# A change to a kernel

A Trainium2 kernel in raw Bass. Each change is traced through the code before it is run; then its result is given, and at the end why.

## The inputs

From the reference program:

~~~python
kernel_name = 'mk_conv_attn_hybrid_d2_conv_nchw512_r4_bd6749'
~~~

The reference program's inputs, by name, type and shape:

~~~text
x: float32 [8, 128, 56, 56]
L0_conv_qkv_w: float32 [384, 128]
L0_conv_rpb: float32 [16, 13, 13]
L0_conv_proj_w: float32 [128, 128]
L0_conv_proj_b: float32 [128]
L1_attn_Wq: float32 [128, 128]
L1_attn_bq: float32 [128]
L1_attn_Wk: float32 [128, 128]
L1_attn_bk: float32 [128]
L1_attn_Wv: float32 [128, 128]
L1_attn_bv: float32 [128]
L1_attn_Wo: float32 [128, 128]
L1_attn_bo: float32 [128]
L1_ffn_qidx: int32 [128, 128]
L1_ffn_scales: float32 [1024]
L1_ffn_W: float32 [128, 128]
~~~

## The kernel

This version passes the check below. Parts that the changes do not touch are left out, as marked.

~~~python
import collections
from contextlib import ExitStack
import numpy as np
import concourse.bass as bass
from concourse import mybir
F32 = mybir.dt.float32
BF16 = mybir.dt.bfloat16
I32 = mybir.dt.int32
ALU = mybir.AluOpType
ACT = mybir.ActivationFunctionType
AX = mybir.AxisListType
P = 128
SIDE = 56
TOK = SIDE * SIDE
BLK = 448
NBLK = TOK // BLK
KSZ = 7
NHEADS = 16
NDIM = P // NHEADS
QI, QJ = 2, 4
WI, WJ = QI + KSZ - 1, QJ + KSZ - 1
KEYS = WI * WJ
UNITS = SIDE // QJ
STRIPS = SIDE // QI
PADJ = KSZ // 2
WIDE = SIDE + 2 * PADJ
VROW = SIDE * 2
MASKED = -1.0e30
ROW_TYPES = [0, 1, 2, 3, 4, 5, STRIPS - 2, STRIPS - 1]
# ... lines 30 to 32 left out
GH = 4
# ... lines 34 to 37 left out
K_PARTS = [0, 0, 0, 1, 1, 2]
ROWS = len(Q_PARTS) * ADIM
ROWSM = ROWS + 3
AUNITS = GROUPS * NBLK
ST_BANKS, MAX_BANK, MAX_BANKS, SUM_BANK, SIDE_BANK = 3, 3, 3, 6, 7
QT = 32
QTILES = GH * BLK // P
MAXES = QTILES * NBLK
MAX_CHUNKS = 21
def max_steps(c):
# ... lines 48 to 56 stand in the diff
PERIOD, FIRST_STRIP = 9, 39
PIECES = [(0, 5), (5, 10), (10, UNITS)]
BLOCK_STRIPS = STRIPS // NBLK
BLOCK_ROWS = BLK // SIDE
# ... lines 61 to 67 stand in the diff
        if attention:
            self.tails(attention)
        if attention in ("first", "middle", "last"):
# ... lines 71 to 84 left out
            self.fix(14, 1, "copy_x", 1)
# ... lines 86 to 94 stand in the diff
            t = k * CHUNKS
# ... lines 96 to 107 left out
    def fix(self, t, sub, task, i):
        if task in SIDE_READER:
            assert (t, sub) not in self.taken, (t, sub, task, self.taken[t, sub])
            self.taken[t, sub] = (task, i)
        self.at[t, sub].append((task, i))
    def place(self, t, task, i):
        sub = 0
        while (t, sub) in self.taken:
            t, sub = t + sub, 1 - sub
        self.fix(t, sub, task, i)
        return t
    def front(self):
# ... lines 120 to 147 left out
        for j in range(NBLK):
# ... lines 149 to 164 left out
            t = self.place(t + 1, "v2", j)
# ... lines 166 to 178 stand in the diff
    c[:, 2 * P:3 * P] = (p[:, None] // 4 == p[None, :] // 4) / 4.0
# ... lines 180 to 186 stand in the diff
def row_type(strip):
    return strip if strip < 2 else 2 + (strip - 2) % 4 if strip < STRIPS - 2 else strip - STRIPS + len(ROW_TYPES)
def ring_runs(rows):
    runs = []
    for row in rows:
        if runs and row % WI == runs[-1][1] + runs[-1][2]:
# ... lines 193 to 198 stand in the diff
    return range(row if strip == 0 else max(row, window_row(strip - 1) + WI), row + WI)
def windows_loaded(strip):
    return sum(len(new_rows(n)) for n in range(strip % 2, strip + 1, 2))
def first_key(i):
    return min(max(i - KSZ // 2, 0), SIDE - KSZ)
def hybrid_block(nc, images, x, consts, qkv_wT, rpb, proj_wT, proj_b, Wq, bq, Wk, bk, Wv, bv, Wo, bo,
                 qidx, scales, WT, out):
    vT_dram = nc.dram_tensor("vT_padded", (SIDE * WIDE, P), F32, kind="Internal").ap()
    q_dram = nc.dram_tensor("q_dram", (images, 3, P, TOK), BF16, kind="Internal").ap()
    k_dram = nc.dram_tensor("k_dram", (images, 3, P, TOK), BF16, kind="Internal").ap()
# ... lines 209 to 211 left out
    with ExitStack() as ctx:
        def sb(name, shape, dt=F32):
            return ctx.enter_context(nc.sbuf_tensor(name, shape, dt))
        def sem(name):
            return ctx.enter_context(nc.semaphore(name))
        C = sb("C", [P, consts.shape[1]])
        ident, mean_w = C[:, 0:P], C[:, P:2 * P]
        group_w, pick_sum = C[:, 2 * P:3 * P], C[:, 3 * P:4 * P]
        head_mask = C[:, 4 * P:4 * P + GH]
        eps5 = C[:, 4 * P + GH:4 * P + GH + 1]
        own_head = C[:, 4 * P + GH + 1:4 * P + GH + 1 + NHEADS]
        W_qkv = sb("W_qkv", [P, 3 * P])
# ... lines 224 to 226 left out
        W_ffn = sb("W_ffn", [P, P])
        bias_cols = sb("bias_cols", [P, 4])
        bv_rows = sb("bv_rows", [P, P])
        nat_bias = sb("nat_bias", [P, len(ROW_TYPES), 3, KEYS])
        X = sb("X", [P, TOK])
        KP = sb("KP", [P, GROUPS, GH, TOK], BF16)
# ... lines 233 to 239 stand in the diff
        tail = sb("tail", [P, 2, BLK])
        normed = sb("normed", [P, BLK])
        X2 = sb("X2", [P, TOK])
        stats = sb("stats", [P, NBLK, 6])
# ... lines 244 to 246 left out
        KR = sb("KR", [P, WI, WIDE])
        Qn = sb("Qn", [P, 2, BLK])
        QB = sb("QB", [P, UNITS, P])
        SC = sb("SC", [P, 2, UNITS, KEYS])
        VTs = SC[:, 1, :, :].rearrange("p u k -> p (u k)")[:, 0:4 * P].rearrange("p (c e) -> p c e", c=4)
        HS = sb("HS", [P, UNITS, KEYS // 2])
        NM = sb("NM", [P, 16])
        SUMS = sb("SUMS", [P, 2, 16])
        PT = sb("PT", [P, UNITS, P])
        VP = sb("VP", [P, UNITS, P])
        PVM = sb("PVM", [P, GH, UNITS, QI * QJ])
        On = sb("On", [P, 2, BLK])
        XL, SQ, SD = sb("XL", [P, BLK]), sb("SQ", [P, BLK]), sb("SD", [P, BLK])
# ... lines 260 to 274 stand in the diff
        x_in, stats_in, gn_cols, gn_in, gn_mean_read, gn_chain = (
            sem("x_in"), sem("stats_in"), sem("gn_cols"), sem("gn_in"), sem("gn_mean_read"), sem("gn_chain"))
# ... lines 277 to 279 left out
        q1_in, q1_read, queries_in = sem("q1_in"), sem("q1_read"), sem("queries_in")
        keys_rolled = sem("keys_rolled")
        scores_in, biased, max_in, shifted, exps = (
            sem("scores_in"), sem("biased"), sem("max_in"), sem("shifted"), sem("exps"))
        sum_halved, paired = sem("sum_halved"), sem("paired")
        summed, inverted, normalised = sem("summed"), sem("inverted"), sem("normalised")
        turned, turned_read = sem("turned"), sem("turned_read")
# ... lines 287 to 294 left out
        keys_in = [sem("keys_in0"), sem("keys_in1")]
        heads_in = [sem("heads_in0"), sem("heads_in1")]
        queries_of_unit, x_moved, y_out = sem("queries_of_unit"), sem("x_moved"), sem("y_out")
        max_scores, max_read, row_max_in, max_turned = (
            sem("max_scores"), sem("max_read"), sem("row_max_in"), sem("max_turned"))
# ... lines 300 to 308 left out
        def wait(eng, s, value):
            if not isinstance(value, int) or value > 0:
                eng.wait_ge(s, value)
        def apart(eng):
            eng.sem_inc(paced, 1)
        def of(b, ahead, per, at):
            return b * per + (ahead * per + at)
# ... lines 316 to 322 left out
            return of(b, 0, NBLK, -1 if k == 0 else max(k - 1 - NBLK, 0))
# ... lines 324 to 329 stand in the diff
            before = [m for m in range(k - AUNITS, k) if Q_SLOTS[m % AUNITS] == Q_SLOTS[k % AUNITS]]
            return before[-1]
        def side_read(b, ahead, task, i):
# ... lines 333 to 366 left out
            if task == "var3":
# ... lines 368 to 373 stand in the diff
        plans = {name: Plan(name in ("first", "middle"), name) for name in ("first", "middle", "last", "after")}
# ... lines 375 to 386 left out
        def _(sp):
            def arrived(s, value):
                wait(sp, s, value)
                if not isinstance(value, int):
                    apart(sp)
            def load(dst, src):
                sp.dma_start(dst, src).then_inc(weights_in, 16)
            cut = (NBLK - 1) * BLK
# ... lines 395 to 402 stand in the diff
            load(W_v[:, :], Wv)
# ... lines 404 to 409 left out
            sp.wait_ge(setup_dve, 1)
            for g in range(GROUPS):
# ... lines 412 to 450 stand in the diff
                        arrived(pv_in, of(b, ahead, STRIPS, 0))
# ... lines 452 to 473 left out
                def store_v2(j):
# ... lines 475 to 478 left out
                    for g in range(GROUPS):
# ... lines 480 to 484 left out
                        sp.dma_start(dst[rows, c + half:c + half + 1, :],
                                     VS[rows, half:half + 1, heads, :].rearrange("p c h e -> p c (h e)")
# ... lines 487 to 492 stand in the diff
                        src = image_of(k_dram, b, ahead)[:, m, 0:GH * ADIM, j * BLK:(j + 1) * BLK] \
# ... lines 494 to 539 left out
                def do(task, i):
                    if task == "store_v1":
                        store_v1(i)
                    elif task == "load_windows":
                        load_windows(i)
                    elif task == "store_k":
                        store_parts(k_dram, k_parts, k_split, k_out, i)
                    elif task == "store_q":
                        store_parts(q_dram, q_parts, q_split, q_out, i)
                    elif task == "store_v2":
                        store_v2(i)
                    elif task == "load_k0":
                        load_k0(i)
                    elif task == "load_k1":
                        load_k1(i)
                    elif task == "load_v":
                        load_v(i)
                    elif task == "load_q":
                        load_q(i)
                    elif task == "send_shift":
                        send_shift(i)
                    elif task == "copy_x":
                        copy_x(i)
                    elif task == "load_x":
                        load_x(i)
                    elif task == "store_out":
                        store_out(i)
                return do
            do = side(0, 0)
            for t in range(ALONE_SLOTS):
                for sub in range(2):
                    for task, i in alone.at[t, sub]:
                        do(task, i)
# ... lines 573 to 581 stand in the diff
                    for sub in range(2):
# ... lines 583 to 585 left out
            sp.wait_ge(y_out, images * (16 * NBLK))
# ... lines 587 to 603 stand in the diff
                    if len(rows):
# ... lines 605 to 611 left out
                    for n, (row, slot, m) in enumerate(runs):
                        ins = G.tensor_copy(KR[:, slot:slot + m, PADJ:PADJ + SIDE], k_img[:, row % (2 * WI):row % (2 * WI) + m, :])
                        if n == len(runs) - 1:
                            ins.then_inc(keys_rolled, 1)
                def spread_queries(s):
# ... lines 617 to 622 stand in the diff
                        src = Qn[:, s // BLOCK_STRIPS % 2, at:at + SIDE].rearrange("p (u o j) -> p u o j", o=1, j=QJ) \
# ... lines 624 to 633 left out
                def gather(s):
# ... lines 635 to 643 left out
                    G.tensor_tensor(o, v[:, 0, :, :, :], v[:, 1, :, :, :], ALU.add).then_inc(out_strip, 1)
# ... lines 645 to 655 stand in the diff
                    wait(pool, stored, of(b, ahead, 16 * NBLK, 16 * j))
# ... lines 657 to 684 left out
                def do(task, i):
                    if task == "roll_keys":
                        roll_keys(i)
                    elif task == "spread_queries":
                        spread_queries(i)
                    elif task == "halve_sum":
                        halve_sum(i)
                    elif task == "gather":
                        gather(i)
                    elif task == "subtract":
                        subtract(i)
                    elif task == "normalise":
                        normalise(i)
                    elif task == "split_k":
                        split(k_full, k_parts, k2_read, k_split, k_out, q_split, i)
                    elif task == "split_q":
                        split(q_full, q_parts, q2_read, q_split, q_out, k_split, i)
                    elif task == "split_max":
                        split_max(i)
                    elif task == "normalise_unit":
                        normalise_unit(i)
# ... lines 706 to 718 left out
            each_image(pool, image)
# ... lines 720 to 736 stand in the diff
                def gn_var(bank):
# ... lines 738 to 754 left out
                def scores(s, p, bank):
                    pe.wait_ge(queries_in, of(b, ahead, STRIPS, s + 1))
# ... lines 757 to 762 stand in the diff
                            ins = mm(PS[r, bank, (u - u0) * KEYS:(u - u0 + 1) * KEYS], QB[:, u, r],
                                     KR[:, :, u * QJ:u * QJ + WJ], start=True, stop=True, tile_position=(0, 32 * g))
                    ins.then_inc(scores_in, 1)
                def turn(s, c, bank):
                    pe.wait_ge(normalised, of(b, ahead, STRIPS, s + 1))
# ... lines 768 to 774 stand in the diff
                    pe.wait_ge(windows_in[s % 2], of(b, ahead, 16 * windows_loaded(STRIPS - 2 + s % 2), 16 * windows_loaded(s)))
                    apart(pe)
                    for u in range(UNITS):
                        for g in range(4):
                            ins = mm(PS[32 * g:32 * g + 32, bank, 32 * u:32 * u + 32],
                                     VP[0:KPAD, u, 32 * g:32 * g + 32], PT[0:KPAD, u, 32 * g:32 * g + 32],
# ... lines 781 to 786 stand in the diff
                    pe.wait_ge(x2_in, of(b, ahead, NBLK, j + 1))
                    across(bank, mean_w, blk(X2, j)).then_inc(mean2_in, 1)
# ... lines 789 to 823 left out
                def do(task, i, bank):
# ... lines 825 to 860 left out
                    elif task == "ffn":
# ... lines 862 to 870 stand in the diff
                    ins = mm(PS[at:at + QT, bank, 0:BLK], QP[0:ROWS, Q_SLOTS[k % AUNITS], t:t + QT],
                             KP[0:ROWS, g, t // BLK, j * BLK:(j + 1) * BLK], start=True, stop=True,
                             tile_position=(0, at))
                ins.then_inc(max_scores, 1)
            def max_bank(k, m):
                return MAX_BANK + (k % AUNITS * MAXES + m) % MAX_BANKS
            def score_for_max(b, k, m):
                if m == 0:
# ... lines 879 to 881 left out
                    if k == NBLK:
                        pe.wait_ge(keys_in[1], of(b, 0, 96, 96))
# ... lines 884 to 890 stand in the diff
                    pe.wait_ge(*side_read(0, 0, *alone.order[n - 8]))
# ... lines 892 to 909 stand in the diff
                do = side(b, 1)
# ... lines 911 to 977 left out
# ... lines 978 to 985 stand in the diff
# ... lines 986 to 998 left out
                def q1(j, bank):
# ... lines 1000 to 1002 left out
                    S.activation(Qn[:, j % 2, :], PS[:, bank, 0:BLK], ACT.Copy,
# ... lines 1004 to 1010 stand in the diff
                    wait(act, pv_in, of(b, ahead, STRIPS, s))
# ... lines 1012 to 1026 left out
                def var2(j, bank):
                    act.wait_ge(var2_in, of(b, ahead, NBLK, j + 1))
                    wait(act, normed2, of(b, ahead, NBLK, j))
                    S.activation(SD[:, :], PS[:, bank, 0:BLK], ACT.Ln, bias=eps5).then_inc(log2, 1)
# ... lines 1031 to 1036 stand in the diff
                                 bias=bias_cols[:, 2:3]).then_inc(k2_read, 1)
# ... lines 1038 to 1061 left out
                def do(task, i, bank):
                    if task == "gn_var":
                        gn_var(bank)
                    elif task == "v1":
                        v1(i, bank)
                    elif task == "q1":
                        q1(i, bank)
                    elif task == "exponentials":
                        exponentials(i)
                    elif task == "turn":
                        turn(i // 4, i % 4, bank)
                    elif task == "values":
                        values(i, bank)
                    elif task == "square2":
                        square2(i)
                    elif task == "var2":
                        var2(i, bank)
                    elif task == "k2":
                        k2(i, bank)
                    elif task == "q2":
                        q2(i, bank)
                    elif task == "negate_max":
                        negate_max(i)
                    elif task == "invert":
                        invert(i)
                    elif task == "square3":
                        square3(i)
                    elif task == "var3":
                        var3(i)
# ... lines 1091 to 1129 left out
        @block.vector
# ... lines 1131 to 1162 stand in the diff
                    apart(dve)
# ... lines 1164 to 1185 left out
                def k1(j, bank):
                    dve.wait_ge(k1_in, of(b, ahead, NBLK, j + 1))
                    wait(dve, keys_rolled, of(b, ahead, STRIPS, max(4 * j - 5, 0)))
# ... lines 1189 to 1217 stand in the diff
                def mean2(j, bank):
# ... lines 1219 to 1257 left out
                def do(task, i, bank):
# ... lines 1259 to 1288 left out
                    elif task == "scale3":
# ... lines 1290 to 1295 stand in the diff
                for sub in range(2):
                    for task, i in alone.at[t, sub]:
                        do(task, i, alone_bank(task, i) if task in SIDE_READER else None)
            def take_max(b, k, m):
# ... lines 1300 to 1319 stand in the diff
                def beside(t, sub):
# ... lines 1321 to 1361 left out
~~~

## The check

Each version is built for the chip and then run in the instruction-level simulator with its race detector on. The run must end, and the outputs must be finite and agree with the reference within bounds. A version can fail by a data race, a semaphore race, a deadlock, NaN or inf, wrong values, a read of memory that it has not written, or a refusal by the build. The simulator fills memory that was never written with NaN and refuses most reads of bytes that still belong to an earlier tile.

## Change 1, to the kernel above

~~~diff
--- before.py
+++ after.py
@@ -48,9 +48,8 @@
     at = (c - MAX_CHUNKS) % CHUNKS
     return range(-(-MAXES * at // CHUNKS), -(-MAXES * (at + 1) // CHUNKS))
 FIRST_STEPS = max_steps(0).start
-MAX_PIECES = [(0, 2), (2, 4), (4, NBLK)]
 def max_step(m):
-    return m // NBLK, m % NBLK
+    return m % QTILES, m // QTILES
 VE = ADIM + 1
 VCOLS = GH * VE
 Q_SLOTS = [0, 1, 2, 0, 1, 2, 0, 1, 2, 3, 0, 1, 2, 3]
@@ -61,7 +60,7 @@
 SIDE_READER = {"gn_mean": "dve", "gn_var": "act", "k1": "dve", "v1": "act", "q1": "act", "scores": "dve",
                "turn": "act", "values": "act", "proj": "dve", "mean2": "dve", "var2": "act", "k2": "act",
                "q2": "act", "v2": "dve", "spread": "act", "project": "dve", "mean3": "dve", "var3": "act",
-               "ffn": "dve", "turn_max": "act"}
+               "ffn": "dve", "turn_max": "act", "first_max": "dve", "combine": "dve"}
 class Plan:
     def __init__(self, front, attention):
         self.at, self.taken = collections.defaultdict(list), {}
@@ -86,9 +85,12 @@
             if attention != "last":
                 self.fix(4, 1, "load_x", 0)
                 self.fix(17, 1, "load_x", 1)
-        if front:
+        if front and attention:
             self.front()
+        elif front:
+            self.front_alone()
         self.order = [self.taken[key] for key in sorted(self.taken)]
+        self.maxima = [i for task, i in self.order if task == "first_max"]
     def tails(self, attention):
         units = {"first": range(1, AUNITS), "after": range(1)}.get(attention, range(AUNITS))
         for k in units:
@@ -166,13 +168,78 @@
             self.fix(t + 1, 1, "store_v2", j)
             self.fix(t + 4, 0, "store_q", j)
         self.fix(t + 5, 1, "load_v", 0)
+    def front_alone(self):
+        for j in range(NBLK):
+            self.fix(j, 0, "stats", j)
+        self.fix(NBLK, 0, "gn_sums", 0)
+        self.place(8, "gn_mean", 0)
+        self.place(9, "gn_var", 0)
+        for j in range(NBLK):
+            self.fix(10 + j, 1, "norm", j)
+            self.fix(10 + j, 1, "fill_table", j)
+            t = self.place(11 + j, "v1", j)
+            self.fix(t + 1, 1, "store_v1", j)
+        self.fix(10 + NBLK, 1, "fill_table", NBLK)
+        self.fix(10 + NBLK, 1, "close_table", 0)
+        start, period = 24, 10
+        at = [start + period * s for s in range(STRIPS + 2)]
+        for s in range(STRIPS):
+            t = at[s]
+            for n in range(3):
+                self.fix(t + n, 0, "scores", 3 * s + n)
+            self.fix(t + 3, 0, "maxima", s)
+            self.fix(t - 3, 1, "roll_keys", s)
+            self.fix(t - 2, 0, "spread_queries", s)
+            self.fix(t + 4, 0, "subtract", s)
+            self.fix(t + 6, 0, "exponentials", s)
+            self.fix(t + 13, 1, "sum_up", s)
+            self.fix(t + 14, 0, "invert_strip", s)
+            self.fix(t + 15, 0, "normalise", s)
+            for c in range(4):
+                self.fix(t + 23 + c, 0, "turn", 4 * s + c)
+            self.fix(t + 19, 0, "load_windows", s)
+            self.fix(t + 28, 0, "values", s)
+            self.fix(t + 31, 0, "gather", s)
+        for j in range(NBLK):
+            t = at[4 * j - 3] if j else 18
+            self.fix(t, 1, "norm", NBLK + j)
+            t = self.place(t + 1, "k1", j)
+            self.place(t, "q1", j)
+        for i in range(len(NF4) + 1):
+            self.fix(at[2] + 8 * i + 7, 1, "dequant", i)
+        self.place(at[2] + 8 * (len(NF4) + 1) + 7, "combine", 0)
+        for j in range(NBLK):
+            t = self.place(at[4 * j + 3] + 32, "proj", j)
+            t = self.place(t + 2, "mean2", j)
+            self.fix(t + 1, 0, "square2", j)
+            t = self.place(t + 2, "var2", j)
+            self.fix(t + 2, 0, "scale2", j)
+            t = self.place(t + 3, "k2", j)
+            self.fix(t + 1, 0, "split_k", j)
+            self.fix(t + 4, 0, "store_k", j)
+            self.fix(t + 7, 0, "load_k0", j)
+            u = self.place(t + 1, "q2", j)
+            self.fix(t + 4, 0, "split_q", j)
+            self.fix(t + 9, 0, "store_q", j)
+            if j < 2:
+                self.fix(t + 13, 0, "load_q", j)
+            u = self.place(u + 1, "v2", j)
+            self.fix(u + 1, 1, "store_v2", j)
+            tiles = [(0, j, q) for q in range(QTILES)]
+            if j in (2, 3):
+                first = (j - 2) * FIRST_STEPS // 2
+                tiles += [(1, *max_step(m)[::-1]) for m in range(first, first + FIRST_STEPS // 2)]
+            gap = (4 * period - 4) / len(tiles)
+            for n, (k, i, q) in enumerate(tiles):
+                self.place(t + 16 + int(gap * n), "first_max", (k, i, q))
+        self.fix(t + 15, 1, "load_v", 0)
 NF4 = [-1.0, -0.6961928009986877, -0.5250730514526367, -0.39491748809814453, -0.28444138169288635,
        -0.18477343022823334, -0.09105003625154495, 0.0, 0.07958029955625534, 0.16093020141124725,
        0.24611230194568634, 0.33791524171829224, 0.44070982933044434, 0.5626170039176941,
        0.7229568362236023, 1.0]
 NF4_BLOCK = 16
 def shape_constants():
-    c = np.zeros((P, 4 * P + GH + 1 + NHEADS), np.float32)
+    c = np.zeros((P, 2 + 4 * P + GH + 1 + NHEADS), np.float32)
     p = np.arange(P)
     c[:, 0:P] = np.eye(P)
     c[:, P:2 * P] = 1.0 / P
@@ -180,7 +247,9 @@
     c[:, 3 * P:4 * P] = p[:, None] == 32 * (p[None, :] // 32) + ADIM
     c[:, 4 * P:4 * P + GH] = (p[:, None] % 32) // NDIM == np.arange(GH)[None, :]
     c[:, 4 * P + GH] = 1e-5
-    c[:, 4 * P + GH + 1:] = p[:, None] // NDIM == np.arange(NHEADS)[None, :]
+    c[:, -2] = p % (QI * QJ) < QJ
+    c[:, -1] = p % (QI * QJ) >= QJ
+    c[:, 4 * P + GH + 1:4 * P + GH + 1 + NHEADS] = p[:, None] // NDIM == np.arange(NHEADS)[None, :]
     return c
 def window_row(strip):
     return min(max(QI * strip - KSZ // 2, 0), SIDE - WI)
@@ -193,6 +262,21 @@
             runs[-1][2] += 1
         else:
             runs.append([row, row % WI, 1])
+    return runs
+def table_runs(kind):
+    s = ROW_TYPES[kind]
+    runs = []
+    for w in range(WI):
+        row, ys = window_row(s) + w, []
+        for i in range(QI * s, QI * s + QI):
+            at = first_key(i) - window_row(s)
+            ys.append(first_key(i) - i + KSZ - 1 + w - at if at <= w < at + KSZ else 2 * KSZ - 1)
+        slot = row % WI
+        if runs and slot == runs[-1][0] + runs[-1][1] and all(
+                y == first + runs[-1][1] and y < 2 * KSZ - 1 for y, first in zip(ys, runs[-1][2])):
+            runs[-1][1] += 1
+        else:
+            runs.append([slot, 1, ys])
     return runs
 def new_rows(strip):
     row = window_row(strip)
@@ -233,7 +317,7 @@
         QP = sb("QP", [P, max(Q_SLOTS) + 1, GH * BLK], BF16)
         VA = sb("VA", [P, GROUPS, CHUNKS * VCOLS + 32])
         PB = [sb(f"PB{n}", [P, GH, BLK]) for n in range(2)]
-        block_max = sb("block_max", [P, QTILES, NBLK])
+        block_max = sb("block_max", [P, 2, QTILES, NBLK])
         row_max = sb("row_max", [P, QTILES])
         shift = sb("shift", [QTILES, 2, P])
         shift_parts = sb("shift_parts", [QTILES, 3, P], BF16)
@@ -260,15 +344,19 @@
         k_full, q_full, rest = sb("k_full", [P, BLK]), sb("q_full", [P, BLK]), sb("rest", [P, BLK])
         k_parts, q_parts = sb("k_parts", [P, 3, BLK], BF16), sb("q_parts", [P, 3, BLK], BF16)
         VS = sb("VS", [P, 4, GROUPS * GH, VE])
-        W_up, codes = PB[0][:, 0, 0:P], PB[0][:, 1, 0:P].bitcast(I32)
-        by_column = PB[1][:, :, :].rearrange("p h t -> p (h t)")[:, 0:3 * 13 * WJ]
+        W_up = QP[:, max(Q_SLOTS), 0:2 * P].bitcast(F32)
+        codes = QP[:, max(Q_SLOTS), 2 * P:4 * P].bitcast(I32)
+        scale_blocks = QP[:, max(Q_SLOTS), 4 * P:4 * P + 2 * (P // NF4_BLOCK)].bitcast(F32)
+        by_column = PB[1][:, :, :].rearrange("p h t -> p (h t)")[:, 0:3 * (2 * KSZ) * WJ]
         zero_words = PB[0][:, 2, 0:PADJ * P]
-        scale_blocks = PB[0][:, 3, 0:P // NF4_BLOCK]
+        strip_buffers = [SC[:, n, :, :] for n in range(2)] + [
+            PB[n].rearrange("p h t -> p (h t)")[:, 0:UNITS * KEYS].rearrange("p (u k) -> p u k", u=UNITS) for n in range(2)]
+        lower_row, upper_row = (C[:, n:n + 1] for n in (consts.shape[1] - 2, consts.shape[1] - 1))
         PS = ctx.enter_context(nc.psum_tensor("PS", [P, 8, 512], F32))
-        weights_in = sem("weights_in")
+        early_in, weights_in = sem("early_in"), sem("weights_in")
         paced = sem("paced")
-        table_filled, table_rows_in, table_cols_in = sem("table_filled"), sem("table_rows_in"), sem("table_cols_in")
-        table_complete = sem("table_complete")
+        table_filled, table_cols_in = sem("table_filled"), sem("table_cols_in")
+        table_half, table_complete = sem("table_half"), sem("table_complete")
         vpad_out = sem("vpad_out")
         setup_dve, setup_chain, setup_pool, setup_pe = (
             sem("setup_dve"), sem("setup_chain"), sem("setup_pool"), sem("setup_pe"))
@@ -324,6 +412,8 @@
         def tokens(unit):
             i = unit % AUNITS % NBLK
             return slice(i * BLK, (i + 1) * BLK)
+        def strip_buffer(s, ahead):
+            return strip_buffers[s % 2] if ahead else strip_buffers[s % 4]
         def exp_buffer(k, c):
             return PB[(k + c) % 2]
         def last_user(k):
@@ -368,6 +458,10 @@
                 return log3, of(b, third(i), NBLK, i + 1)
             if task == "ffn":
                 return ffn_out, of(b, third(i), NBLK, i + 1)
+            if task == "first_max":
+                return max_read, alone.maxima.index(i) + 1
+            if task == "combine":
+                return setup_dve, len(NF4) + 3
             assert task == "turn_max"
             return shift_negated, of(b, 0, AUNITS, i + 1)
         alone = Plan(True, None)
@@ -395,8 +489,23 @@
             pieces = [slice(0, cut), slice(cut, TOK)]
             for p in pieces:
                 sp.dma_start(X2[:, p], xv[0][:, p]).then_inc(x_in, 16)
-            load(C[:, :], consts)
-            load(W_qkv[:, :], qkv_wT)
+            sp.dma_start(C[:, :], consts).then_inc(early_in, 16)
+            sp.dma_start(W_qkv[:, :], qkv_wT).then_inc(early_in, 16)
+            stage1 = by_column.rearrange("p (t r k) -> p t r k", t=3, r=2 * KSZ)
+            sp.wait_ge(table_filled, 3)
+            for t, j0 in enumerate((0, QJ, SIDE - QJ)):
+                for qi in range(QI):
+                    for qj in range(QJ):
+                        j = j0 + qj
+                        at = first_key(j) - (j0 - PADJ)
+                        rx = first_key(j) - j + KSZ - 1
+                        q = qi * QJ + qj
+                        sp.dma_start(stage1[q:P:QI * QJ, t, 0:2 * KSZ - 1, at:at + KSZ],
+                                     rpb[:, :, rx:rx + KSZ]).then_inc(table_cols_in, 16)
+            zeros = zero_words[0:SIDE, :].rearrange("p (k e) -> p k e", k=PADJ)
+            v_img = vT_dram.rearrange("(y x) c -> y x c", x=WIDE)
+            sp.dma_start(v_img[:, 0:PADJ, :], zeros).then_inc(vpad_out, 16)
+            sp.dma_start(v_img[:, PADJ + SIDE:WIDE, :], zeros).then_inc(vpad_out, 16)
             load(W_proj[:, :], proj_wT)
             load(W_q[:, :], Wq)
             load(W_k[:, :], Wk)
@@ -412,39 +521,8 @@
                 for j in range(GH):
                     h = g * GH + j
                     load(W_o[32 * j:32 * j + ADIM, g, :], Wo[h * ADIM:(h + 1) * ADIM, :])
-            stage1 = by_column.rearrange("p (t r k) -> p t r k", t=3, r=13)
-            sp.wait_ge(table_filled, 3)
-            for t, j0 in enumerate((0, QJ, SIDE - QJ)):
-                for qi in range(QI):
-                    for qj in range(QJ):
-                        j = j0 + qj
-                        at = first_key(j) - (j0 - PADJ)
-                        rx = first_key(j) - j + KSZ - 1
-                        q = qi * QJ + qj
-                        sp.dma_start(stage1[q:P:QI * QJ, t, :, at:at + KSZ],
-                                     rpb[:, :, rx:rx + KSZ]).then_inc(table_cols_in, 16)
-            sp.wait_ge(table_cols_in, 16 * 3 * QI * QJ)
-            table_rows = 0
-            for r, s in enumerate(ROW_TYPES):
-                for q in range(QI * QJ):
-                    i = QI * s + q // QJ
-                    at = first_key(i) - window_row(s)
-                    ry = first_key(i) - i + KSZ - 1
-                    for row, slot, n in ring_runs(range(window_row(s) + at, window_row(s) + at + KSZ)):
-                        y = ry + row - (window_row(s) + at)
-                        sp.dma_start(nat_bias[q:P:QI * QJ, r, :, slot * WJ:(slot + n) * WJ],
-                                     stage1[q:P:QI * QJ, :, y:y + n, :].rearrange("p t r k -> p t (r k)")
-                                     ).then_inc(table_rows_in, 16)
-                        table_rows += 1
-            zeros = zero_words[0:SIDE, :].rearrange("p (k e) -> p k e", k=PADJ)
-            v_img = vT_dram.rearrange("(y x) c -> y x c", x=WIDE)
-            sp.dma_start(v_img[:, 0:PADJ, :], zeros).then_inc(vpad_out, 16)
-            sp.dma_start(v_img[:, PADJ + SIDE:WIDE, :], zeros).then_inc(vpad_out, 16)
             sp.wait_ge(vpad_out, 32)
-            sp.wait_ge(table_rows_in, 16 * table_rows)
-            sp.sem_inc(table_complete, 1)
             sp.wait_ge(setup_pool, 5)
-            sp.wait_ge(setup_dve, len(NF4) + 3)
             def side(b, ahead):
                 def store_v1(j):
                     if j == 0:
@@ -487,6 +565,7 @@
                                      ).then_inc(v_out, 16)
                 def load_k0(j):
                     arrived(k_out, of(b, ahead, 16 * NBLK, 16 * (j + 1)))
+                    arrived(keys_in[0], of(b, ahead, 96 * NBLK, 96 * j))
                     if ahead == 1:
                         arrived(st_ready, of(b, 0, AUNITS * GH * CHUNKS, NBLK * GH * CHUNKS))
                     for n, m in enumerate(K_PARTS):
@@ -573,9 +652,8 @@
             for n in range(len(K_PARTS)):
                 do("load_k1", n)
             do("load_v", 1)
-            do("load_q", 0)
-            do("load_q", 1)
             do("send_shift", 0)
+            sp.wait_ge(setup_dve, len(NF4) + 3)
             def image(b, kind):
                 do = side(b, 1)
                 for t in range(AUNITS * CHUNKS):
@@ -587,17 +665,17 @@
         @block.gpsimd
         def _(pool):
             G = nc.gpsimd
+            G.memset(VS[:, :, :, :], 1.0).then_inc(setup_pool, 1)
+            pool.wait_ge(setup_pool, 1)
+            G.memset(PT[64:96, :, :], 0.0).then_inc(setup_pool, 1)
+            pool.wait_ge(setup_pool, 2)
+            G.memset(VP[64:96, :, :], 0.0).then_inc(setup_pool, 1)
+            pool.wait_ge(setup_pool, 3)
+            G.memset(VA[:, :, :], 0.0).then_inc(setup_pool, 1)
+            pool.wait_ge(setup_pool, 4)
             G.memset(KP[96:128, :, :, :], 1.0).then_inc(setup_pool, 1)
-            pool.wait_ge(setup_pool, 1)
-            G.memset(VA[:, :, :], 0.0).then_inc(setup_pool, 1)
-            pool.wait_ge(setup_pool, 2)
-            G.memset(VS[:, :, :, :], 1.0).then_inc(setup_pool, 1)
-            pool.wait_ge(setup_pool, 3)
-            G.memset(PT[64:96, :, :], 0.0).then_inc(setup_pool, 1)
-            pool.wait_ge(setup_pool, 4)
-            G.memset(VP[64:96, :, :], 0.0).then_inc(setup_pool, 1)
             pool.wait_ge(setup_pool, 5)
-            pool.wait_ge(weights_in, 16 * 22)
+            pool.wait_ge(early_in, 32)
             def side(b, ahead):
                 def roll_keys(s):
                     rows = new_rows(s)
@@ -617,6 +695,16 @@
                     pool.wait_ge(q1_read, of(b, ahead, NBLK, s // BLOCK_STRIPS + 1))
                     wait(pool, scores_in, of(b, ahead, 3 * STRIPS, 3 * s))
                     apart(pool)
+                    if ahead == 0:
+                        for i in range(QI):
+                            at = (s % BLOCK_STRIPS * QI + i) * SIDE
+                            dst = QB[:, :, 0:32].rearrange("p u (h i j) -> p u h i j", h=GH, i=QI)[:, :, :, i, :]
+                            src = Qn[:, s // BLOCK_STRIPS % 2, at:at + SIDE] \
+                                .rearrange("p (u o j) -> p u o j", o=1, j=QJ).to_broadcast([P, UNITS, GH, QJ])
+                            m = head_mask.rearrange("p (o h a) -> p o h a", o=1, a=1).to_broadcast([P, UNITS, GH, QJ])
+                            ins = G.tensor_tensor(dst, src, m, ALU.mult)
+                        ins.then_inc(queries_in, 1)
+                        return
                     for i in range(QI):
                         at = (s % BLOCK_STRIPS * QI + i) * SIDE
                         dst = QB.rearrange("p u (h i j) -> p u h i j", h=NHEADS, i=QI)[:, :, :, i, :]
@@ -645,11 +733,13 @@
                 def subtract(s):
                     pool.wait_ge(max_in, of(b, ahead, STRIPS, s + 1))
                     m = NM[:, 0:UNITS].rearrange("p (u o) -> p u o", o=1).to_broadcast([P, UNITS, KEYS])
-                    G.tensor_tensor(SC[:, s % 2, :, :], SC[:, s % 2, :, :], m, ALU.add).then_inc(shifted, 1)
+                    sc = strip_buffer(s, ahead)
+                    G.tensor_tensor(sc, sc, m, ALU.add).then_inc(shifted, 1)
                 def normalise(s):
                     pool.wait_ge(inverted, of(b, ahead, STRIPS, s + 1))
                     r = SUMS[:, 1, 0:UNITS].rearrange("p (u o) -> p u o", o=1).to_broadcast([P, UNITS, KEYS])
-                    G.tensor_tensor(SC[:, s % 2, :, :], SC[:, s % 2, :, :], r, ALU.mult).then_inc(normalised, 1)
+                    sc = strip_buffer(s, ahead)
+                    G.tensor_tensor(sc, sc, r, ALU.mult).then_inc(normalised, 1)
                 def split(full, parts, read, split_, stored, other, j):
                     pool.wait_ge(read, of(b, ahead, NBLK, j + 1))
                     apart(pool)
@@ -720,17 +810,21 @@
         @block.tensor
         def _(pe):
             mm = nc.tensor.matmul
-            pe.wait_ge(setup_dve, len(NF4) + 2)
-            pe.wait_ge(weights_in, 16 * 22)
-            pe.wait_ge(setup_pool, 1)
-            mm(PS[:, 0, 0:P], normed[:, 0:P], W_up, start=True, stop=True).then_inc(setup_pe, 1)
-            pe.wait_ge(setup_dve, len(NF4) + 3)
+            pe.wait_ge(early_in, 32)
             def across(bank, weights, rhs, n=BLK):
                 for at in range(0, P, 32):
                     ins = mm(PS[at:at + 32, bank, 0:n], weights[:, at:at + 32], rhs, start=True, stop=True,
                              tile_position=(0, at))
                 return ins
             def side(b, ahead):
+                def combine(bank):
+                    pe.wait_ge(setup_dve, len(NF4) + 2)
+                    across(bank, normed[:, 0:P], W_up, P).then_inc(setup_pe, 1)
+                def first_max(i, bank):
+                    k, j, q = i
+                    pe.wait_ge(keys_in[0], 96 * (j + 1))
+                    pe.wait_ge(queries_of_unit, 96 * (k + 1))
+                    max_tile(k, q, j, bank)
                 def gn_mean(bank):
                     pe.wait_ge(gn_cols, of(b, ahead, 2, 1))
                     across(bank, group_w, gn[:, 0:1], 1).then_inc(gn_in, 1)
@@ -757,6 +851,15 @@
                     pe.wait_ge(keys_rolled, of(b, ahead, STRIPS, s + 1))
                     apart(pe)
                     u0, u1 = PIECES[p]
+                    if ahead == 0:
+                        for u in range(u0, u1):
+                            for g in range(4):
+                                r = slice(32 * g, 32 * g + 32)
+                                ins = mm(PS[r, bank, (u - u0) * KEYS:(u - u0 + 1) * KEYS], QB[r, u, 0:32],
+                                         KR[r, :, u * QJ:u * QJ + WJ], start=True, stop=True,
+                                         tile_position=(32 * g, 32 * g))
+                        ins.then_inc(scores_in, 1)
+                        return
                     for u in range(u0, u1):
                         for g in range(4):
                             r = slice(32 * g, 32 * g + 32)
@@ -768,7 +871,7 @@
                     apart(pe)
                     for u in range(4 * c, min(4 * c + 4, UNITS)):
                         ins = nc.tensor.transpose(PS[0:KEYS, bank, (u % 4) * P:(u % 4 + 1) * P],
-                                                  SC[:, s % 2, u, :], ident)
+                                                  strip_buffer(s, ahead)[:, u, :], ident)
                     ins.then_inc(turned, 1)
                 def values(s, bank):
                     pe.wait_ge(turned_read, of(b, ahead, 4 * STRIPS, 4 * s + 4))
@@ -781,6 +884,8 @@
                                      start=True, stop=True, tile_position=(0, 32 * g))
                     ins.then_inc(pv_in, 1)
                 def proj(j, bank):
+                    if ahead == 0 and j == 0:
+                        pe.wait_ge(weights_in, 16 * 20)
                     pe.wait_ge(out_strip, of(b, ahead, STRIPS, BLOCK_STRIPS * (j + 1)))
                     across(bank, W_proj, On[:, j % 2, :]).then_inc(proj_in, 1)
                 def mean2(j, bank):
@@ -862,9 +967,12 @@
                         ffn(i, bank)
                     elif task == "turn_max":
                         turn_max(i, bank)
+                    elif task == "first_max":
+                        first_max(i, bank)
+                    elif task == "combine":
+                        combine(bank)
                 return do
-            def max_tile(k, m, bank):
-                q, j = max_step(m)
+            def max_tile(k, q, j, bank):
                 g = k % AUNITS // NBLK
                 for at in range(0, P, QT):
                     t = q * P + at
@@ -884,7 +992,7 @@
                     apart(pe)
                 lag = 0 if m == 0 and k % AUNITS == 0 else MAX_BANKS - 1
                 wait(pe, max_read, of(b, 0, AUNITS * MAXES, k * MAXES + m - lag))
-                max_tile(k, m, max_bank(k, m))
+                max_tile(k, *max_step(m), max_bank(k, m))
             do = side(0, 0)
             for n, (task, i) in enumerate(alone.order):
                 if n >= 8:
@@ -892,18 +1000,7 @@
                 do(task, i, alone_bank(task, i))
             for task, i in alone.order[-8:]:
                 pe.wait_ge(*side_read(0, 0, task, i))
-            pe.wait_ge(keys_in[0], 96 * NBLK)
-            pe.wait_ge(queries_of_unit, 96)
-            for m in range(0, MAXES, NBLK):
-                for j0, j1 in MAX_PIECES:
-                    if m:
-                        pe.wait_ge(max_read, m - NBLK + j1)
-                    for j in range(j0, j1):
-                        max_tile(0, m + j, j)
-            pe.wait_ge(queries_of_unit, 2 * 96)
-            for m in range(FIRST_STEPS):
-                pe.wait_ge(max_read, MAXES + max(m - MAX_BANKS + 1, 0))
-                max_tile(1, m, max_bank(1, m))
+            pe.wait_ge(setup_pool, 5)
             do("turn_max", 0, SIDE_BANK)
             def image(b, kind):
                 plan = plans[kind]
@@ -978,8 +1075,8 @@
         @block.scalar
         def _(act):
             nc.scalar.preload_act_table_set("natural_log_exp_and_others")
-            act.wait_ge(weights_in, 16 * 22)
-            act.wait_ge(setup_pool, 5)
+            act.wait_ge(early_in, 32)
+            act.wait_ge(setup_pool, 2)
             S = nc.scalar
             def side(b, ahead):
                 def gn_var(bank):
@@ -1004,7 +1101,7 @@
                                  scale=float(NDIM) ** -0.5).then_inc(q1_read, 1)
                 def exponentials(s):
                     act.wait_ge(shifted, of(b, ahead, STRIPS, s + 1))
-                    v = SC[:, s % 2, :, :].rearrange("p u k -> p (u k)")
+                    v = strip_buffer(s, ahead).rearrange("p u k -> p (u k)")
                     S.activation(v, v, ACT.Exp).then_inc(exps, 1)
                 def turn(s, c, bank):
                     act.wait_ge(turned, of(b, ahead, 4 * STRIPS, 4 * s + c + 1))
@@ -1031,6 +1128,8 @@
                     act.wait_ge(log2, of(b, ahead, NBLK, j + 1))
                     S.activation(SD[:, :], SD[:, :], ACT.Exp, scale=-0.5).then_inc(rstd2, 1)
                 def k2(j, bank):
+                    if ahead == 0 and j == 0:
+                        act.wait_ge(weights_in, 16 * 20)
                     act.wait_ge(k2_in, of(b, ahead, NBLK, j + 1))
                     wait(act, k_split, of(b, ahead, 4 * NBLK, 4 * j))
                     S.activation(k_full[:, :], PS[:, bank, 0:BLK], ACT.Identity,
@@ -1131,32 +1230,55 @@
         def _(dve):
             V = nc.vector
             V.memset(W_o[:, :, :], 0.0).then_inc(setup_dve, 1)
-            V.memset(nat_bias[:, :, :, :], MASKED).then_inc(table_filled, 1)
             V.memset(by_column, MASKED).then_inc(table_filled, 1)
             V.memset(zero_words, 0.0).then_inc(table_filled, 1)
             V.memset(KR[:, :, :], 0.0).then_inc(table_filled, 1)
-            dve.wait_ge(weights_in, 16 * 22)
-            w, term = normed[:, 0:P], tail[:, 0, 0:P]
-            for k, value in enumerate(NF4):
-                V.tensor_scalar(term, codes, float(k), value, ALU.is_equal, ALU.mult).then_inc(setup_chain, 1)
-                dve.wait_ge(setup_chain, k + 1)
-                if k == 0:
-                    V.tensor_copy(w, term).then_inc(setup_dve, 1)
-                else:
-                    V.tensor_tensor(w, w, term, ALU.add).then_inc(setup_dve, 1)
-                dve.wait_ge(setup_dve, k + 2)
-            wv = w.rearrange("p (n e) -> p n e", e=NF4_BLOCK)
-            s = scale_blocks.rearrange("p (n o) -> p n o", o=1).to_broadcast([P, P // NF4_BLOCK, NF4_BLOCK])
-            V.tensor_tensor(wv, wv, s, ALU.mult).then_inc(setup_dve, 1)
-            dve.wait_ge(setup_pe, 1)
-            V.tensor_copy(W_ffn[:, :], PS[:, 0, 0:P]).then_inc(setup_dve, 1)
-            dve.wait_ge(table_complete, 1)
-            dve.wait_ge(vpad_out, 32)
-            dve.wait_ge(table_filled, 4)
-            dve.wait_ge(setup_pool, 5)
+            dve.wait_ge(early_in, 32)
+            dve.wait_ge(table_filled, 3)
             def side(b, ahead):
+                def fill_table(r):
+                    stage1 = by_column.rearrange("p (t r k) -> p t r k", t=3, r=2 * KSZ)
+                    if r == 0:
+                        dve.wait_ge(table_cols_in, 16 * 3 * QI * QJ)
+                    runs = table_runs(r)
+                    for slot, n, (y0, y1) in runs:
+                        out = nat_bias[:, r, :, slot * WJ:(slot + n) * WJ]
+                        V.tensor_scalar(out, stage1[:, :, y1:y1 + n, :].rearrange("p t r k -> p t (r k)"), upper_row, None,
+                                        ALU.mult).then_inc(table_half, 1)
+                    done = sum(len(table_runs(i)) for i in range(r + 1))
+                    dve.wait_ge(table_half, done)
+                    for slot, n, (y0, y1) in runs:
+                        out = nat_bias[:, r, :, slot * WJ:(slot + n) * WJ]
+                        V.scalar_tensor_tensor(out=out, in0=stage1[:, :, y0:y0 + n, :].rearrange("p t r k -> p t (r k)"),
+                                               scalar=lower_row, in1=out, op0=ALU.mult, op1=ALU.add).then_inc(table_complete, 1)
+                def close_table():
+                    dve.wait_ge(table_complete, sum(len(table_runs(r)) for r in range(len(ROW_TYPES))))
+                    dve.wait_ge(vpad_out, 32)
+                def dequant(i):
+                    w, term = normed[:, 0:P], tail[:, 0, 0:P]
+                    if i == 0:
+                        dve.wait_ge(weights_in, 16 * 20)
+                    if i == len(NF4):
+                        wv = w.rearrange("p (n e) -> p n e", e=NF4_BLOCK)
+                        sv = scale_blocks.rearrange("p (n o) -> p n o", o=1).to_broadcast([P, P // NF4_BLOCK, NF4_BLOCK])
+                        V.tensor_tensor(wv, wv, sv, ALU.mult).then_inc(setup_dve, 1)
+                        return
+                    V.tensor_scalar(term, codes, float(i), NF4[i], ALU.is_equal, ALU.mult).then_inc(setup_chain, 1)
+                    dve.wait_ge(setup_chain, i + 1)
+                    if i == 0:
+                        V.tensor_copy(w, term).then_inc(setup_dve, 1)
+                    else:
+                        V.tensor_tensor(w, w, term, ALU.add).then_inc(setup_dve, 1)
+                    dve.wait_ge(setup_dve, i + 2)
+                def combine(bank):
+                    dve.wait_ge(setup_pe, 1)
+                    V.tensor_copy(W_ffn[:, :], PS[:, bank, 0:P]).then_inc(setup_dve, 1)
+                def first_max(i, bank):
+                    k, j, q = i
+                    dve.wait_ge(max_scores, alone.maxima.index(i) + 1)
+                    V.tensor_reduce(block_max[:, k, q, j:j + 1], PS[:, bank, 0:BLK], AX.X, ALU.max).then_inc(max_read, 1)
                 def stats_of(j):
-                    dve.wait_ge(x_in, of(b, ahead, 32, 16 if j < NBLK - 1 else 32))
+                    dve.wait_ge(x_in, of(b, ahead, 32, 16 if ahead and j < NBLK - 1 else 32))
                     V.bn_stats(stats[:, j, :], blk(X2, j)).then_inc(stats_in, 1)
                 def gn_sums():
                     dve.wait_ge(stats_in, of(b, ahead, NBLK, NBLK))
@@ -1189,29 +1311,37 @@
                     V.tensor_copy(Kn[:, j % 2, :], PS[:, bank, 0:BLK]).then_inc(k1_read, 1)
                 def scores(s, p, bank):
                     dve.wait_ge(scores_in, of(b, ahead, 3 * STRIPS, 3 * s + p + 1))
-                    wait(dve, turned, of(b, ahead, 4 * STRIPS, 4 * (s - 1)))
+                    wait(dve, turned, of(b, ahead, 4 * STRIPS, 4 * (s - (1 if ahead else 3))))
                     if s == 1 and p == 0:
                         dve.wait_ge(vT_out, of(b, ahead, 32 * NBLK, 32 * NBLK))
                     u0 = PIECES[p][0]
                     for v0, v1_, kind in (((0, 1, 0), (1, 5, 1)), ((5, 10, 1),), ((10, 13, 1), (13, 14, 2)))[p]:
                         m = v1_ - v0
                         ins = V.tensor_tensor(
-                            SC[:, s % 2, v0:v1_, :],
+                            strip_buffer(s, ahead)[:, v0:v1_, :],
                             PS[:, bank, (v0 - u0) * KEYS:(v1_ - u0) * KEYS].rearrange("p (u k) -> p u k", u=m),
                             nat_bias[:, row_type(s), kind:kind + 1, :].to_broadcast([P, m, KEYS]), ALU.add)
                     ins.then_inc(biased, 1)
                 def maxima(s):
                     dve.wait_ge(biased, of(b, ahead, 3 * STRIPS, 3 * s + 3))
                     wait(dve, shifted, of(b, ahead, STRIPS, s))
-                    V.tensor_reduce(NM[:, 0:UNITS], SC[:, s % 2, :, :], AX.X, ALU.max, negate=True).then_inc(max_in, 1)
+                    V.tensor_reduce(NM[:, 0:UNITS], strip_buffer(s, ahead), AX.X, ALU.max, negate=True).then_inc(max_in, 1)
                 def sum_up(s):
-                    dve.wait_ge(sum_halved, of(b, ahead, STRIPS, s + 1))
+                    if ahead == 0:
+                        dve.wait_ge(exps, s + 1)
+                        wait(dve, inverted, s)
+                        V.tensor_reduce(SUMS[:, 0, 0:UNITS], strip_buffer(s, 0), AX.X, ALU.add).then_inc(summed, 1)
+                        return
+                    dve.wait_ge(sum_halved, of(b, 0, STRIPS, s + 1))
                     V.tensor_reduce(SUMS[:, 0, 0:UNITS], HS[:, :, :], AX.X, ALU.add).then_inc(summed, 1)
                 def invert_strip(s):
                     dve.wait_ge(summed, of(b, ahead, STRIPS, s + 1))
                     wait(dve, normalised, of(b, ahead, STRIPS, s))
                     V.reciprocal(SUMS[:, 1, 0:UNITS], SUMS[:, 0, 0:UNITS]).then_inc(inverted, 1)
                 def proj(j, bank):
+                    if ahead == 0 and j == 0:
+                        dve.wait_ge(weights_in, 16 * 20)
+                        dve.wait_ge(setup_pool, 1)
                     dve.wait_ge(proj_in, of(b, ahead, NBLK, j + 1))
                     V.scalar_tensor_tensor(out=blk(X2, j), in0=PS[:, bank, 0:BLK], scalar=bias_cols[:, 0:1],
                                            in1=blk(X2, j), op0=ALU.add, op1=ALU.add).then_inc(x2_in, 1)
@@ -1290,6 +1420,16 @@
                         scale3(i)
                     elif task == "ffn":
                         ffn(i)
+                    elif task == "fill_table":
+                        fill_table(i)
+                    elif task == "close_table":
+                        close_table()
+                    elif task == "dequant":
+                        dequant(i)
+                    elif task == "combine":
+                        combine(bank)
+                    elif task == "first_max":
+                        first_max(i, bank)
                 return do
             do = side(0, 0)
             for t in range(ALONE_SLOTS):
@@ -1300,20 +1440,13 @@
                 dve.wait_ge(max_scores, of(b, 0, AUNITS * MAXES, k * MAXES + m + 1))
                 bank = MAX_BANK + (k % AUNITS * MAXES + m) % MAX_BANKS
                 q, j = max_step(m)
-                V.tensor_reduce(block_max[:, q, j:j + 1], PS[:, bank, 0:BLK], AX.X, ALU.max).then_inc(max_read, 1)
+                V.tensor_reduce(block_max[:, k % 2, q, j:j + 1], PS[:, bank, 0:BLK], AX.X, ALU.max).then_inc(max_read, 1)
             def row_maxima(b, k):
                 dve.wait_ge(max_read, of(b, 0, AUNITS * MAXES, (k + 1) * MAXES))
                 wait(dve, max_turned, of(b, 0, AUNITS, k))
-                V.tensor_reduce(row_max[:, :], block_max[:, :, :], AX.X, ALU.max).then_inc(row_max_in, 1)
+                V.tensor_reduce(row_max[:, :], block_max[:, k % 2, :, :], AX.X, ALU.max).then_inc(row_max_in, 1)
                 dve.wait_ge(row_max_in, of(b, 0, AUNITS, k + 1))
-            for m in range(0, MAXES, NBLK):
-                for j0, j1 in MAX_PIECES:
-                    dve.wait_ge(max_scores, m + j1)
-                    V.tensor_reduce(block_max[:, m // NBLK, j0:j1], PS[:, j0:j1, 0:BLK], AX.X,
-                                    ALU.max).then_inc(max_read, j1 - j0)
             row_maxima(0, 0)
-            for m in range(FIRST_STEPS):
-                take_max(0, 1, m)
             def image(b, kind):
                 plan = plans[kind]
                 do = side(b, 1)
~~~

### Trace

1. Inventory, in diff order.
- `max_step` becomes `(m % QTILES, m // QTILES)`; `MAX_PIECES` goes.
- `first_max` and `combine` become side readers on the vector engine; `alone.maxima` is new.
- `front_alone` is a new schedule for the first image, period 10.
- `consts` gains two columns; `table_runs` is new.
- `block_max` gains a factor 2; `W_up`, `codes`, `scale_blocks` move to QP slot 3; `by_column` has 14 rows; `strip_buffers` rings SC and PB.
- `early_in` takes over from `weights_in` for C and W_qkv; `table_half` is new, `table_rows_in` goes.
- SP: column table loads move forward, row copies vanish, `load_k0` gains a wait, the final `load_q` calls go.
- Pool: memsets are reordered, `spread_queries` has a narrow form.
- PE: narrow `scores`, `combine`, `first_max`; the MAX_PIECES loops go.
- ACT: waits shrink. DVE: `fill_table`, `close_table`, `dequant`, `combine`, `first_max`, changed `sum_up`; the bulk maxima go.

2. Constants. Columns are 2+512+4+1+16. `own_head` still covers its 16, and -2 and -1 hold the row masks. `lower_row` is 1 where p%8<4, which is qi=0. `C` is loaded under `early_in`, and every engine using the masks waits for 32. No missing writer.

3. Table. `stage1` has 3*14*10=420 floats inside PB[1], all set to MASKED; DMAs fill rows 0:13 in 24 transfers, and `fill_table` waits for 384. Row 13 stays MASKED. `table_runs` walks all eight w, so every slot of nat_bias gets a write. A masked y of 13 cannot extend a run, so the slice ends at 14 at most. The first pass writes upper*value, waits for `table_half`, then adds lower*value; one product is a signed zero, so the result is finite. Kinds 0..6 run at slots 10..16 and kind 7 at 17. `close_table` waits for all completions before scores at 24. Ordered.

4. Does the new ring overwrite live data? Strips 2 and 3 use PB[0] and PB[1], 1120 floats of 1792. `zero_words` at 896..1280 overlaps strip 2, but `close_table` waits `vpad_out` 32; `by_column` was read by DVE and completed. Scores(s) waits `turned` at 4*(s-3): for s=4 that is 4, strip 0 fully turned. For s=27 it is 96, strips 0..23, and 23%4==27%4. SC[:,1] as VTs is closed by the `vT_out` wait at s==1.

5. Narrow scores. QB columns 0:32 are h*8+i*4+j, masked by local head. Operands QB[32g:32g+32] and KR of the same partitions land in PS partitions 32g, tile (32g,32g), consistent with start partitions. The output quadrants differ between the four tiles of a bank. The Trainium skill quotes a warning about row tiles sharing a bank, while its measured collision is for one bank and quadrant; each quadrant here has one row tile only. No established fault.

6. Setup. Weights count 22-2=20. VS is ready at `setup_pool` 1, waited in `proj`; PT at 2, waited by ACT; VP, VA and KP at 5, waited by SP. ROWS is six times ADIM=16, 96, so `first_max` does not read KP[96:128], and PE waits 5 before `turn_max`. QP slot 3: 256+256+16 bf16 columns, 4-byte aligned; slots 0 and 1 are those used by units 0 and 1. `dequant` waits 20 weights; the increments of `setup_dve` go 1 (the `W_o` memset), 2..17, product 18, copy 19; `combine` waits 18 and `side_read` 19. Consistent. The hidden `load_q` waits cannot be checked here.

7. sum_up. The alone form reads the strip after `exps` s+1 and waits `inverted` s before rewriting SUMS. Since the first image no longer increments `sum_halved`, `of(b, 0, STRIPS, s + 1)` has the right base for later images. Closed.

8. Number of maxima in the alone part. QTILES=4*448//128=14, MAXES=98. With 25 chunks, at=(0-21)%25=4 and FIRST_STEPS=ceil(98*4/25)=16. Unit 1 tiles: j=2 adds m=0..7, j=3 adds m=8..15. Total 98+16=114, matching what `take_max` later expects from unit 1, m=16: 98+16+1=115. Totals agree.

9. In what order are the 114 taken? Block j=0 gives 14 increments of `max_read`, j=1 reaches 28, j=2 reaches 50 (14+8), j=3 reaches 72, j=4 86, j=5 100, j=6 114. So the unit 1 tiles come before blocks 4, 5 and 6 of unit 0. The write is `V.tensor_reduce(block_max[:, k, q, j:j + 1], ...).then_inc(max_read, 1)`.

10. Next reader: `row_maxima(0, 0)` directly follows the alone loop. It runs `dve.wait_ge(max_read, of(b, 0, AUNITS * MAXES, (k + 1) * MAXES))`, which is 98, then reads `block_max[:, 0, :, :]`. Value 98 is reached 12 tiles into block 5 (86+12). The two last tiles of block 5 and all 14 of block 6, which are unit 0 columns, lie beyond it. The removed loop had only unit 0 increments before this wait, so 98 meant all of unit 0; now it does not.

11. Does another wait cover the last tiles? `max_turned` is waited at 0, hence skipped. Each `first_max` on DVE waits `max_scores` n, and PE issued that tile only after `side_read` of the entry eight back, so the wait for 114 implies `max_read` at about 106. Block 6 tiles start at k2's slot +16 and spread over 36 slots, past `v2` and `store_v2`, so the final entries of the order are these tiles and no later DVE task waits on them. PE's drain of the last eight lies on PE; DVE does not wait for it before `row_maxima`. The last eight writes of block_max, q=6..13 at j=6, remain without an increment wait.

12. Is queue order on DVE enough? The Trainium skill's VectorE page says the pipeline drain does not make a same-engine read after write safe, and a stale read was measured when no semaphore stood between. Here the wait is present but already met by older increments, so the last reduce and the row reduce are adjacent with no effective order. The kernel uses such waits for other same-engine chains (`setup_chain`, `table_half`, `row_max_in`). The double buffering k%2 separates units 0 and 1 but does not help within unit 0.

13. Weighing. Tables, ring, narrow scores and counters hold on the printed lines; hidden `load_q` waits and the builder's acceptance of the views are residual doubts. The miscounted `max_read` wait applies on every schedule: a read of block_max[:,0] beside up to eight unordered writes. The forecast is a data race reported on block_max.

Verdict before the run: it fails with a data race (chance of passing: 14 in 100).

### Result

The version failed with a data race.

~~~text
RaceCondition: Single-core race (core 0)
READ(block_max) without proper synchronization with prior op WRITE(block_max) which is DVE instruction #481, but this READ is only synchronized with DVE instructions through #480.
Prior Instruction I-92605 : DVE TensorReduce wait:S[max_scores]>=107 out=[dt.float32@block_max_set+48:[[196, 128], [1, 1]]] in=[dt.float32@PS_set+2048:[[4096, 128], [1, 448]]] op=AluOpType.max axis=AxisListType.X  update:S[max_read]++1
Current Instruction I-92621 : DVE TensorReduce wait:S[max_read]>=98 out=[dt.float32@row_max_set:[[14, 128], [1, 14]]] in=[dt.float32@block_max_set:[[196, 128], [7, 14], [1, 7]]] op=AluOpType.max axis=AxisListType.X  update:S[row_max_in]++1
~~~

## Trying a fix

Steps 9 to 11 already found this fault: the current TensorReduce in `row_maxima(0, 0)` waits `max_read`>=98, while the prior write, the 107th `first_max` at `max_scores`>=107, lies beyond it. A full wait needs `len(alone.maxima)`, 114.

~~~diff
--- before.py
+++ after.py
@@ -1447,4 +1447,5 @@
                 V.tensor_reduce(row_max[:, :], block_max[:, k % 2, :, :], AX.X, ALU.max).then_inc(row_max_in, 1)
                 dve.wait_ge(row_max_in, of(b, 0, AUNITS, k + 1))
+            dve.wait_ge(max_read, len(alone.maxima))
             row_maxima(0, 0)
             def image(b, kind):
~~~

The new wait reaches 114 only after every `first_max` reduce has landed, so all 98 columns of unit 0 are ordered before the row reduce. All 114 increments precede it on the vector engine and need nothing later, so no deadlock arises. Unit 1 ends at 196 in one total, and its remaining steps still start at 115. The remaining risk is a later fault in left-out tasks that the early stop hid. Chance of passing: 83 in 100.

The patched version passed the check.

The run confirms that the wait for 114 removes the reported race and that no other fault shows in the simulator; the patched version was not run on a chip. The patch cures the fault. The 114th increment belongs to unit 0's last tile, so the wait asks for no more than the row reduce needs. It gives up no part of the change, and no printed line shows another place to mend.

## Why change 1 failed

The rule comes from the message: a read must be synchronised with the last write that it needs, on the same vector engine queue too. The VectorE page of the Trainium skill adds that the pipeline drain does not protect such a read. Before the change only unit 0's increments stood ahead of 98, so the count then meant that all of unit 0 had landed.

On a chip the named pair has later DVE reduces between, and the page says one intervening op removed the staleness. The final write, element 97, is adjacent to the read; whether it is stale there is not settled (not run).

The trace in hindsight. The forecast was right. Steps 9 to 11 decided it, and they hold: 98 falls inside block 5, and PE's lag of eight leaves q=6..13 at j=6 uncovered. Step 8's 25 chunks and step 6's `ADIM` of 16 rest on left-out lines; the message fits 100 increments before block 6, and so 16 tiles of unit 1. The patched version keeps the table, the ring and the narrow scores, so the check accepts them, as it does the unprinted `load_q` waits doubted in step 6. Step 12 leaves out the page's note that one intervening DVE op removed the staleness, which matters for seven of the eight tiles.

To carry over. When a change interleaves a second unit's increments on a counting semaphore, recount which writes have happened at each old threshold, and check same-engine readers against the last write they need.
